# A change to a kernel

A Trainium2 kernel in Tile. Each change is traced through the code before it is run; then its result is given, and at the end why.

## The inputs

From the reference program:

~~~python
kernel_name = 'mk_seq_preln_d1_jaxref_r2_0b256b'
~~~

The reference program's inputs, by name, type and shape:

~~~text
L0_attn_x: float32 [8, 2048, 512]
L0_attn_A_log: float32 [512, 16]
L0_attn_D: float32 [512]
L0_attn_x_proj_w: float32 [96, 512]
L0_attn_dt_proj_w: float32 [512, 64]
L0_attn_dt_proj_b: float32 [512]
L0_ffn_weight_q: int8 [512, 512]
L0_ffn_weight_scale: float32 [512]
L0_ffn_bias: float32 [512]
~~~

## The kernel

This version passes the check below.

~~~python
from contextlib import ExitStack
import concourse.bass as bass
import concourse.tile as tile
from concourse import mybir
from concourse.bass import ds, ts
from concourse.masks import make_identity
from concourse._compat import with_exitstack
F32 = mybir.dt.float32
BF16 = mybir.dt.bfloat16
I8 = mybir.dt.int8
I32 = mybir.dt.int32
AF = mybir.ActivationFunctionType
ALU = mybir.AluOpType
AX = mybir.AxisListType
P = 128
T = 512
LN_EPS = 1e-05
Q_EPS = 1e-06
ROUND = 12582912.0
DIAG_STATES = [1, 4, 9, 13]
PREP_AT = dict(
    stats=(-19, -17, -15, -13),
    aggregate=(-18, -16, -14, -12),
    rstd=-11,
    norm=(5, 6, 7, 8),
    xnt_pe=(10, 12, 14, 16),
    xnt_act=(11, 13, 15, 17),
    xp_pe=(18, 19, 20, 22),
    xp_act=23,
    bt_pe=24,
    bt_act=25,
    dt_pe=(27, 29, 31, 33),
    softplus=(28, 30, 32, 34),
    dlt_pe=(36, 38, 40, 42),
    du=(37, 39, 41, 43),
)
POST_AT = dict(
    load=(0, 6),
    residual=(8, 10, 12, 13),
    stats=(15, 18, 20, 22),
    aggregate=(16, 19, 21, 23),
    rstd=23,
    norm=(29, 31, 33, 34),
    amax=(33, 36),
    scales=37,
    inverses=41,
    add_bias=(39, 43),
    rnd=(46, 47, 48, 49),
    q_pe=(50, 53, 59, 65),
    q_act=(52, 55, 61, 67),
    o_pe=(56, 62, 68, 71),
    o_out=(58, 64, 70, 73),
    add_x1=(65, 74),
    store=(71, 80),
)
LATE_AT = dict(
    load=(0, 6),
    residual=(8, 10, 12, 13),
    stats=(15, 18, 20, 22),
    aggregate=(16, 19, 21, 23),
    rstd=23,
    norm=(25, 27, 29, 30),
    amax=(28, 31),
    scales=33,
    inverses=36,
    add_bias=(35, 39),
    rnd=(37, 38, 39, 40),
    q_pe=(38, 41, 47, 53),
    q_act=(40, 43, 49, 55),
    o_pe=(44, 50, 56, 59),
    o_out=(46, 52, 58, 61),
    add_x1=(53, 61),
    store=(60, 66),
)
SKIP_AT = (45, 47, 49, 51)
EXP_NONE = (28, 29, 30, 31, 32, 33, 34)
EXP_TWO = (23, 25, 35, 36, 37, 39, 41)
@with_exitstack
def kernel_body(
    ctx: ExitStack,
    tc: tile.TileContext,
    x: bass.AP,
    a_log: bass.AP,
    d_skip: bass.AP,
    xproj_t: bass.AP,
    dtproj_t: bass.AP,
    dt_b: bass.AP,
    wq_t: bass.AP,
    w_scale: bass.AP,
    bias: bass.AP,
    out: bass.AP,
):
    nc = tc.nc
    B, L, DM = x.shape
    N = a_log.shape[1]
    R = dtproj_t.shape[0]
    E = xproj_t.shape[1]
    OUT = w_scale.shape[0]
    ND = DM // P
    NT = T // P
    G = 4
    NG = N // G
    NPAIR = N // 2
    CPB = L // T
    NCHUNK = B * CPB
    assert OUT == T == DM
    xf = x.flatten_outer_dims().rearrange("(k c p) d -> k p c d", p=P, c=NT)
    of = out.flatten_outer_dims()
    const = ctx.enter_context(tc.tile_pool(name="const", bufs=1))
    xpool = ctx.enter_context(tc.tile_pool(name="xp", bufs=3))
    chan = ctx.enter_context(tc.tile_pool(name="chan", bufs=2))
    bcp = ctx.enter_context(tc.tile_pool(name="bc", bufs=3))
    work = ctx.enter_context(tc.tile_pool(name="work", bufs=2))
    small = ctx.enter_context(tc.tile_pool(name="small", bufs=6))
    dram = ctx.enter_context(tc.tile_pool(name="dram", bufs=2, space=bass.MemoryType.DRAM))
    diagd = ctx.enter_context(tc.tile_pool(name="diagd", bufs=1, space=bass.MemoryType.DRAM))
    ps_y = ctx.enter_context(tc.tile_pool(name="ps_y", bufs=1, space=bass.MemoryType.PSUM))
    ps_b = ctx.enter_context(tc.tile_pool(name="ps_b", bufs=3, space=bass.MemoryType.PSUM))
    ps_m = ctx.enter_context(tc.tile_pool(name="ps_m", bufs=1, space=bass.MemoryType.PSUM))
    pin = tc.keep_in_program_order
    xn = {}
    def load_x(k):
        t = xpool.tile([P, NT, DM], F32, tag="x", name=f"x_{k}")
        pin(nc.sync.dma_start(out=t, in_=xf[k]))
        xn[k] = t
    x_0 = xpool.tile([P, NT, DM], F32, tag="x", name="x_0")
    for i in range(NT):
        pin(nc.sync.dma_start(out=x_0[:, i, :], in_=xf[0][:, i, :]))
    xn[0] = x_0
    ident = const.tile([P, P], F32, name="ident")
    make_identity(nc, ident)
    alog_sb = const.tile([P, ND, N], F32, name="alog_sb")
    pin(nc.scalar.dma_start(out=alog_sb, in_=a_log.rearrange("(c p) n -> p c n", p=P)))
    xproj_sb = const.tile([P, ND, E], F32, name="xproj_sb")
    pin(nc.scalar.dma_start(out=xproj_sb, in_=xproj_t.rearrange("(c p) e -> p c e", p=P)))
    dtproj_sb = const.tile([P, DM], F32, name="dtproj_sb")
    pin(nc.gpsimd.memset(dtproj_sb, 0.0))
    pin(nc.scalar.dma_start(out=dtproj_sb[:R], in_=dtproj_t))
    xp = const.tile([P, T], F32, name="xp")
    pin(nc.gpsimd.memset(xp, 0.0))
    dtb_sb = const.tile([P, ND], F32, name="dtb_sb")
    pin(nc.scalar.dma_start(out=dtb_sb, in_=dt_b.rearrange("(c p) -> p c", p=P)))
    dsk_sb = const.tile([P, ND], F32, name="dsk_sb")
    pin(nc.scalar.dma_start(out=dsk_sb, in_=d_skip.rearrange("(c p) -> p c", p=P)))
    if NCHUNK > 1:
        load_x(1)
    wq_i32 = work.tile([P, ND, OUT // 4], I32, tag="hc", bufs=3, name="wq_i32")
    pin(nc.sync.dma_start(out=wq_i32, in_=wq_t.rearrange("(c p) o -> p c o", p=P)))
    nhalf = const.tile([P, NT], F32, name="nhalf")
    pin(nc.gpsimd.memset(nhalf, -0.5))
    zeros = work.tile([P, T], F32, tag="hc", bufs=3, name="zeros")
    pin(nc.vector.memset(zeros, 0.0))
    a_exp = const.tile([P, ND, N], F32, name="a_exp")
    pin(nc.scalar.activation(a_exp, alog_sb, AF.Exp))
    warm = small.tile([P, NT], F32, tag="warm", bufs=1, name="warm")
    pin(nc.scalar.activation(warm, nhalf, AF.Softplus))
    a_neg = const.tile([P, ND, N], F32, name="a_neg")
    diag_d = const.tile([P, ND, P], F32, name="diag_d")
    wq_sb = const.tile([P, ND, OUT], BF16, name="wq_sb")
    ws_b = const.tile([P, OUT], F32, name="ws_b")
    bias_b = const.tile([P, OUT], F32, name="bias_b")
    state = [const.tile([P, ND], F32, name=f"state_{n}") for n in range(N)]
    DIAG = DIAG_STATES
    dg_dram = [diagd.tile([len(DIAG), P, NT, P], F32, name=f"dg_{j}") for j in range(2)]
    def is_diag(k, n):
        return n in DIAG or (k == 0 and n == 0)
    def zero_diagonals(j):
        for i in range(len(DIAG)):
            pin(nc.sync.dma_start(out=dg_dram[j][i], in_=zeros.rearrange("p (i t) -> p i t", t=P)))
    def late_constants():
        pin(nc.vector.tensor_scalar(a_neg, a_exp, -1.0, None, ALU.mult))
    def gpsimd_constants():
        for d in range(ND):
            pin(
                nc.gpsimd.tensor_scalar(
                    diag_d[:, d, :], ident, dsk_sb[:, d : d + 1], None, ALU.mult
                )
            )
        pin(nc.gpsimd.tensor_copy(wq_sb, wq_i32.bitcast(I8)))
    SLOTS = N * ND
    xn_t, delta, b_t = {}, {}, {}
    cts, bcs = {}, {}
    sts = {}
    mvs, nmrs, rstds, x1, zs, qts = {}, {}, {}, {}, {}, {}
    das, pbs, bts, hs, hcs, ys = {}, {}, {}, {}, {}, {}
    def stats(key, i, n, src):
        if i == 0:
            mvs[key] = small.tile([P, n, 2], F32, tag=f"mv{n}", name=f"mv_{key}")
        st = small.tile([P, 6], F32, tag="st", name=f"st_{key}_{i}")
        pin(nc.vector.bn_stats(st, src))
        sts[key, i] = st
    def aggregate(key, i):
        pin(nc.vector.bn_aggr(mvs[key][:, i, :], sts.pop((key, i))))
    def rstd_of(key, n):
        ve = small.tile([P, n], F32, tag="ve", name=f"ve_{key}")
        pin(nc.gpsimd.tensor_scalar(ve, mvs[key][:, :, 1], LN_EPS, None, ALU.add))
        rstd = small.tile([P, n], F32, tag="rstd", name=f"rstd_{key}")
        pin(nc.gpsimd.tensor_tensor(rstd, ve, nhalf[:, :n], ALU.pow))
        nm = small.tile([P, n], F32, tag="nm", name=f"nm_{key}")
        pin(nc.gpsimd.tensor_scalar(nm, mvs.pop(key)[:, :, 0], -1.0, None, ALU.mult))
        nmr = small.tile([P, n], F32, tag="nmr", name=f"nmr_{key}")
        pin(nc.gpsimd.tensor_tensor(nmr, nm, rstd, ALU.mult))
        nmrs[key], rstds[key] = nmr, rstd
    def store_diagonals(k):
        dg = dg_dram[k % 2]
        for j, n in enumerate(DIAG):
            pin(
                nc.sync.dma_start(
                    out=bass.AP(
                        tensor=dg.tensor,
                        offset=dg.offset + j * P * NT * P,
                        ap=[[NT * P + 1, P], [P, NT]],
                    ),
                    in_=b_t[k][:, :, n],
                )
            )
    def misc(name):
        return ps_m.tile([P, T], F32, tag="ps", name=name)
    def prep(k):
        key = f"a{k}"
        st = {}
        def norm(i):
            pin(
                nc.scalar.activation(
                    xn[k][:, i, :],
                    xn[k][:, i, :],
                    AF.Identity,
                    bias=nmrs[key][:, i : i + 1],
                    scale=rstds[key][:, i : i + 1],
                )
            )
        def xnt_pe(d):
            pt = misc(f"pxn_{k}_{d}")
            for i in range(NT):
                pin(nc.tensor.transpose(pt[:, ts(i, P)], xn[k][:, i, ts(d, P)], ident))
            st["pt", d] = pt
        def xnt_act(d):
            if d == 0:
                xn_t[k] = chan.tile([P, ND, T], F32, tag="xnT", name=f"xnT_{k}")
            pin(nc.scalar.copy(xn_t[k][:, d, :], st.pop(("pt", d))))
        def xp_pe(d):
            if d == 0:
                st["pp"] = misc(f"pxp_{k}")
            pin(
                nc.tensor.matmul(
                    st["pp"][:E],
                    lhsT=xproj_sb[:, d, :],
                    rhs=xn_t[k][:, d, :],
                    start=(d == 0),
                    stop=(d == ND - 1),
                )
            )
        def xp_act():
            pin(nc.scalar.copy(xp[:E], st.pop("pp")[:E]))
            bc = dram.tile([N, T], F32, tag="bc", name=f"bc_{k}")
            pin(nc.sync.dma_start(out=bc, in_=xp[R + N : E]))
            bcs[k] = bc
        def bt_pe():
            pt = misc(f"pbt_{k}")
            for i in range(NT):
                pin(
                    nc.tensor.transpose(
                        pt[:, ds(i * E, E)], xp[:E, ts(i, P)], ident[:E, :E]
                    )
                )
            st["pbt"] = pt
        def bt_act():
            t = chan.tile([P, NT, N], F32, tag="BT", name=f"BT_{k}")
            pin(
                nc.scalar.copy(
                    t, st.pop("pbt")[:, : NT * E].rearrange("p (i e) -> p i e", e=E)[:, :, R : R + N]
                )
            )
            b_t[k] = t
            store_diagonals(k)
        def dt_pe(d):
            pd = misc(f"pdt_{k}_{d}")
            pin(
                nc.tensor.matmul(
                    pd, lhsT=dtproj_sb[:, ts(d, P)], rhs=xp, start=True, stop=True
                )
            )
            st["pd", d] = pd
        def softplus(d):
            if d == 0:
                delta[k] = chan.tile([P, ND, T], F32, tag="delta", name=f"delta_{k}")
            pin(
                nc.scalar.activation(
                    delta[k][:, d, :], st.pop(("pd", d)), AF.Softplus, bias=dtb_sb[:, d : d + 1]
                )
            )
        def dlt_pe(i):
            pt = misc(f"pdl_{k}_{i}")
            for d in range(ND):
                pin(nc.tensor.transpose(pt[:, ts(d, P)], delta[k][:, d, ts(i, P)], ident))
            st["pdl", i] = pt
        def du(i):
            t = xn[k][:, i, :]
            pin(nc.vector.tensor_tensor(t, st.pop(("pdl", i)), t, ALU.mult))
        at = PREP_AT
        each = dict(
            stats=lambda i: stats(key, i, NT, xn[k][:, i, :]),
            aggregate=lambda i: aggregate(key, i),
            norm=norm,
            xnt_pe=xnt_pe,
            xnt_act=xnt_act,
            xp_pe=xp_pe,
            dt_pe=dt_pe,
            softplus=softplus,
            dlt_pe=dlt_pe,
            du=du,
        )
        once = dict(rstd=lambda: rstd_of(key, NT), xp_act=xp_act, bt_pe=bt_pe, bt_act=bt_act)
        steps = []
        for name, step in each.items():
            for i, slot in enumerate(at[name]):
                steps.append((slot, lambda step=step, i=i: step(i)))
        for name, step in once.items():
            steps.append((at[name], step))
        return sorted(steps, key=lambda at: at[0])
    def prep_first(second):
        x = xn[0]
        mv = small.tile([P, NT, 2], F32, tag=f"mv{NT}", name="mv_0")
        ve = small.tile([P, NT], F32, tag="ve", name="ve_0")
        rstd = small.tile([P, NT], F32, tag="rstd", name="rstd_0")
        nmr = small.tile([P, NT], F32, tag="nmr", name="nmr_0")
        xnt = chan.tile([P, ND, T], F32, tag="xnT", name="xnT_0")
        xn_t[0] = xnt
        dl = chan.tile([P, ND, T], F32, tag="delta", name="delta_0")
        delta[0] = dl
        bt = chan.tile([P, NT, N], F32, tag="BT", name="BT_0")
        b_t[0] = bt
        pts, pps = {}, {}
        def measure(i):
            st = small.tile([P, 6], F32, tag="st", name=f"st_0_{i}")
            pin(nc.vector.bn_stats(st, x[:, i, :]))
            pin(nc.vector.bn_aggr(mv[:, i, :], st))
            one = slice(i, i + 1)
            pin(nc.vector.tensor_scalar(ve[:, one], mv[:, i, 1:2], LN_EPS, None, ALU.add))
            pin(nc.gpsimd.tensor_tensor(rstd[:, one], ve[:, one], nhalf[:, one], ALU.pow))
        def norm(i):
            one = slice(i, i + 1)
            pin(
                nc.vector.tensor_scalar(
                    nmr[:, one], mv[:, i, 0:1], -1.0, rstd[:, one], ALU.mult, ALU.mult
                )
            )
            pin(
                nc.scalar.activation(
                    x[:, i, :], x[:, i, :], AF.Identity, bias=nmr[:, one], scale=rstd[:, one]
                )
            )
        def turn(i):
            pt = ps_b.tile([P, T], F32, tag="b", name=f"pxn_0_{i}")
            for d in range(ND):
                pin(nc.tensor.transpose(pt[:, ts(d, P)], x[:, i, ts(d, P)], ident))
            pts[i] = pt
        def turned(i):
            pin(
                nc.scalar.copy(
                    xnt[:, :, ts(i, P)], pts.pop(i).rearrange("p (d t) -> p d t", t=P)
                )
            )
        def project(i):
            pp = misc(f"pxp_0_{i}")
            for d in range(ND):
                pin(
                    nc.tensor.matmul(
                        pp[:E, :P],
                        lhsT=xproj_sb[:, d, :],
                        rhs=xnt[:, d, ts(i, P)],
                        start=(d == 0),
                        stop=(d == ND - 1),
                    )
                )
            pin(nc.vector.tensor_copy(xp[:E, ts(i, P)], pp[:E, :P]))
        def dt(i):
            for d in range(ND):
                if i == 0:
                    pps[d] = ps_y.tile([P, T], F32, tag=f"y{d}", name=f"pdt_0_{d}")
                pin(
                    nc.tensor.matmul(
                        pps[d][:, ts(i, P)],
                        lhsT=dtproj_sb[:, ts(d, P)],
                        rhs=xp[:, ts(i, P)],
                        start=True,
                        stop=True,
                    )
                )
        pw = misc("pwarm")
        for _ in range(9):
            pin(nc.tensor.matmul(pw[:, :P], lhsT=ident, rhs=ident, start=True, stop=True))
        measure(0)
        measure(1)
        norm(0)
        turn(0)
        measure(2)
        norm(1)
        turn(1)
        turned(0)
        measure(3)
        norm(2)
        turn(2)
        turned(1)
        late_constants()
        norm(3)
        project(0)
        turn(3)
        turned(2)
        turned(3)
        project(1)
        dt(0)
        project(2)
        dt(1)
        project(3)
        dt(2)
        bc = dram.tile([N, T], F32, tag="bc", name="bc_0")
        pin(nc.sync.dma_start(out=bc, in_=xp[R + N : E]))
        bcs[0] = bc
        for step in second[:4]:
            step()
        dt(3)
        pbt = ps_b.tile([P, T], F32, tag="b", name="pbt_0")
        for i in range(NT):
            pin(nc.tensor.transpose(pbt[:, ds(i * E, E)], xp[:E, ts(i, P)], ident[:E, :E]))
        pin(
            nc.vector.tensor_copy(
                bt, pbt[:, : NT * E].rearrange("p (i e) -> p i e", e=E)[:, :, R : R + N]
            )
        )
        load_c(0)
        for s in range(2):
            bts[s] = work.tile([P, NT, P], F32, tag="dg", bufs=2, name=f"dg_0_{s}")
            for i in range(NT):
                pin(
                    nc.gpsimd.tensor_scalar(
                        bts[s][:, i, :], ident, bt[:, i, s : s + 1], None, ALU.mult
                    )
                )
        for d in range(ND):
            pin(
                nc.scalar.activation(
                    dl[:, d, :], pps[d], AF.Softplus, bias=dtb_sb[:, d : d + 1]
                )
            )
            pt = ps_b.tile([P, T], F32, tag="b", name=f"pdl_0_{d}")
            for i in range(NT):
                pin(nc.tensor.transpose(pt[:, ts(i, P)], dl[:, d, ts(i, P)], ident))
            t = x[:, :, ts(d, P)]
            pin(nc.vector.tensor_tensor(t, pt.rearrange("p (i d) -> p i d", d=P), t, ALU.mult))
            if d in (1, 2):
                b_pe(d - 1)
        for step in second[4:]:
            step()
        gpsimd_constants()
        zero_diagonals(0)
        store_diagonals(0)
        pin(nc.sync.dma_start(out=ws_b, in_=w_scale.partition_broadcast(P)))
        pin(nc.sync.dma_start(out=bias_b, in_=bias.partition_broadcast(P)))
        zero_diagonals(1)
    def post(k):
        key = f"f{k}"
        st = {}
        def load(j):
            t = work.tile([P, 2, DM], F32, tag="x1", bufs=3, name=f"x1_{k}_{j}")
            pin(nc.sync.dma_start(out=t, in_=xf[k][:, ds(2 * j, 2), :]))
            x1[k, j] = t
        def x1_of(i):
            return x1[k, i // 2][:, i % 2, :]
        def residual(i):
            pin(nc.vector.tensor_tensor(x1_of(i), ys.pop((k, i)), x1_of(i), ALU.add))
        def norm(i):
            if i == 0:
                zs[k] = work.tile([P, NT, DM], F32, tag="z", bufs=1, name=f"z_{k}")
            pin(
                nc.scalar.activation(
                    zs[k][:, i, :],
                    x1_of(i),
                    AF.Identity,
                    bias=nmrs[key][:, i : i + 1],
                    scale=rstds[key][:, i : i + 1],
                )
            )
        def add_bias(j):
            t = x1[k, j]
            b = bias_b.unsqueeze(1).to_broadcast([P, 2, OUT])
            pin(nc.gpsimd.tensor_tensor(t, t, b, ALU.add))
        def amax(j):
            if j == 0:
                st["am"] = small.tile([P, NT], F32, tag="am", name=f"am_{k}")
            two = slice(2 * j, 2 * j + 2)
            pin(
                nc.vector.tensor_reduce(
                    st["am"][:, two], zs[k][:, two, :], AX.X, ALU.max, apply_absolute_value=True
                )
            )
        def scales():
            xs = small.tile([P, NT], F32, tag="xs", name=f"xs_{k}")
            pin(nc.gpsimd.tensor_scalar(xs, st["am"], Q_EPS, 1.0 / 127.0, ALU.max, ALU.mult))
            st["xs"] = xs
        def inverses():
            rs = small.tile([P, NT], F32, tag="rs", name=f"rs_{k}")
            pin(nc.vector.reciprocal(rs, st["xs"]))
            st["rs"] = rs
        def rnd(i):
            z = zs[k][:, i, :]
            pin(nc.scalar.activation(z, z, AF.Copy, bias=ROUND, scale=st["rs"][:, i : i + 1]))
        def q_pe(i):
            pz = misc(f"pz_{k}_{i}")
            for d in range(ND):
                pin(nc.tensor.transpose(pz[:, ts(d, P)], zs[k][:, i, ts(d, P)], ident))
            st["pz", i] = pz
        def q_act(i):
            qt = work.tile([P, ND, P], BF16, tag="qT", name=f"qT_{k}_{i}")
            pin(
                nc.scalar.activation(
                    qt, st.pop(("pz", i)).rearrange("p (d t) -> p d t", t=P), AF.Copy, bias=-ROUND
                )
            )
            qts[i] = qt
        def o_pe(i):
            po = misc(f"po_{k}_{i}")
            qt = qts.pop(i)
            for d in range(ND):
                pin(
                    nc.tensor.matmul(
                        po, lhsT=qt[:, d, :], rhs=wq_sb[:, d, :], start=(d == 0), stop=(d == ND - 1)
                    )
                )
            st["po", i] = po
        def o_out(i):
            pin(
                nc.vector.scalar_tensor_tensor(
                    zs[k][:, i, :],
                    st.pop(("po", i)),
                    st["xs"][:, i : i + 1],
                    ws_b,
                    ALU.mult,
                    ALU.mult,
                )
            )
        def add_x1(j):
            o = zs[k][:, ds(2 * j, 2), :]
            pin(nc.gpsimd.tensor_tensor(o, o, x1.pop((k, j)), ALU.add))
        def store(j):
            pin(
                nc.sync.dma_start(
                    out=of[ds(k * T + 2 * j * P, 2 * P), :].rearrange("(c p) d -> p c d", p=P),
                    in_=zs[k][:, ds(2 * j, 2), :],
                )
            )
        at = POST_AT if k < NCHUNK - 2 else LATE_AT
        each = dict(
            residual=residual,
            stats=lambda i: stats(key, i, NT, x1_of(i)),
            aggregate=lambda i: aggregate(key, i),
            norm=norm,
            rnd=rnd,
            q_pe=q_pe,
            q_act=q_act,
            o_pe=o_pe,
            o_out=o_out,
        )
        pair = dict(load=load, amax=amax, add_bias=add_bias, add_x1=add_x1, store=store)
        once = dict(rstd=lambda: rstd_of(key, NT), scales=scales, inverses=inverses)
        steps = []
        for name, step in (each | pair).items():
            for i, slot in enumerate(at[name]):
                steps.append((slot, lambda step=step, i=i: step(i)))
        for name, step in once.items():
            steps.append((at[name], step))
        return sorted(steps, key=lambda at: at[0])
    LAST = NCHUNK * N
    def exp_unit(u):
        s, d = divmod(u, ND)
        if s >= LAST:
            return
        k, n = divmod(s, N)
        t = work.tile([P, T], F32, tag="da", bufs=10, name=f"da_{k}_{n}_{d}")
        pin(nc.scalar.activation(t, delta[k][:, d, :], AF.Exp, scale=a_neg[:, d, n : n + 1]))
        das[u] = t
    def bt_piece(s, i):
        if s >= LAST:
            return
        k, n = divmod(s, N)
        if is_diag(k, n):
            if i == 0:
                bts[s] = work.tile([P, NT, P], F32, tag="dg", bufs=2, name=f"dg_{k}_{n}")
                pin(nc.sync.dma_start(out=bts[s], in_=dg_dram[k % 2][DIAG.index(n)]))
            return
        if i == 0:
            bts[s] = work.tile([P, NT, DM], F32, tag="bT", bufs=3, name=f"bT_{k}_{n}")
        pin(
            nc.scalar.activation(
                bts[s][:, i, :], xn[k][:, i, :], AF.Copy, scale=b_t[k][:, i, n : n + 1]
            )
        )
    def b_pe(u):
        s, d = divmod(u, ND)
        if s >= LAST:
            return
        k, n = divmod(s, N)
        pb = ps_b.tile([P, T], F32, tag="b", name=f"pb_{k}_{n}_{d}")
        for i in range(NT):
            if is_diag(k, n):
                pin(
                    nc.tensor.matmul(
                        pb[:, ts(i, P)],
                        lhsT=xn[k][:, i, ts(d, P)],
                        rhs=bts[s][:, i, :],
                        start=True,
                        stop=True,
                    )
                )
            else:
                pin(nc.tensor.transpose(pb[:, ts(i, P)], bts[s][:, i, ts(d, P)], ident))
        pbs[u] = pb
    def scan(u):
        s, d = divmod(u, ND)
        k, n = divmod(s, N)
        if d == 0:
            hs[s] = work.tile([P, ND, T], F32, tag="h", bufs=3, name=f"h_{k}_{n}")
        pin(
            nc.vector.tensor_tensor_scan(
                hs[s][:, d, :],
                das.pop(u),
                pbs.pop(u),
                0.0 if k % CPB == 0 else state[n][:, d : d + 1],
                ALU.mult,
                ALU.add,
            )
        )
    def load_c(s):
        if s >= LAST:
            return
        k, n = divmod(s, N)
        t = bcp.tile([P, 2, T], F32, tag="c", name=f"c_{k}_{n}")
        pin(nc.sync.dma_start(out=t, in_=bcs[k][ds(n, 2), :].partition_broadcast(P)))
        cts[s // 2] = t
    def c_mult(s):
        if s < 0 or s >= LAST - 1:
            return
        k, n = divmod(s, N)
        h = hs.pop(s)
        if k % CPB != CPB - 1:
            pin(nc.gpsimd.tensor_copy(state[n], h[:, :, T - 1]))
        hc = work.tile([P, ND, T], F32, tag="hc", bufs=3, name=f"hc_{k}_{n}")
        c = cts[s // 2][:, n % 2, :]
        pin(nc.gpsimd.tensor_tensor(hc, h, c.unsqueeze(1).to_broadcast([P, ND, T]), ALU.mult))
        hcs[s] = hc
    def y_pe(s, i):
        if s < 0 or s >= LAST - 1:
            return
        k, n = divmod(s, N)
        if n == 0:
            y = ps_y.tile([P, DM], F32, tag=f"y{i}", name=f"y_{k}_{i}")
            ys[k, i] = y
        y = ys[k, i]
        for d in range(ND):
            pin(
                nc.tensor.matmul(
                    y[:, ts(d, P)],
                    lhsT=hcs[s][:, d, ts(i, P)],
                    rhs=ident,
                    is_transpose=True,
                    start=(n == 0 and d == 0),
                    stop=(n == N - 1 and d == ND - 1),
                    skip_group_check=True,
                )
            )
    def skip_pe(k, i):
        for d in range(ND):
            pin(
                nc.tensor.matmul(
                    ys[k, i][:, ts(d, P)],
                    lhsT=xn_t[k][:, d, ts(i, P)],
                    rhs=diag_d[:, d, :],
                    start=False,
                    stop=False,
                    skip_group_check=True,
                )
            )
    def finish():
        k, s = NCHUNK - 1, LAST - 1
        h = hs.pop(s)
        hc = work.tile([P, ND, T], F32, tag="hc", bufs=3, name=f"hc_{k}_{N - 1}")
        c = cts[s // 2][:, (N - 1) % 2, :]
        for d in range(ND):
            pin(nc.vector.tensor_tensor(hc[:, d, :], h[:, d, :], c, ALU.mult))
            for i in range(NT):
                pin(
                    nc.tensor.matmul(
                        ys[k, i][:, ts(d, P)],
                        lhsT=hc[:, d, ts(i, P)],
                        rhs=ident,
                        is_transpose=True,
                        start=False,
                        stop=(d == ND - 1),
                        skip_group_check=True,
                    )
                )
        mv = small.tile([P, NT, 2], F32, tag=f"mv{NT}", name="mv_last")
        am = small.tile([P, NT], F32, tag="am", name="am_last")
        xs = small.tile([P, NT], F32, tag="xs", name="xs_last")
        rs = small.tile([P, NT], F32, tag="rs", name="rs_last")
        ve = small.tile([P, NT], F32, tag="ve", name="ve_last")
        rstd = small.tile([P, NT], F32, tag="rstd", name="rstd_last")
        nmr = small.tile([P, NT], F32, tag="nmr", name="nmr_last")
        z_all = work.tile([P, NT, DM], F32, tag="z", bufs=1, name="z_last")
        def x1_of(i):
            return x1[k, i // 2][:, i % 2, :]
        def measure(i):
            one = slice(i, i + 1)
            t = x1_of(i)
            pin(nc.vector.tensor_tensor(t, ys.pop((k, i)), t, ALU.add))
            st = small.tile([P, 6], F32, tag="st", name=f"st_last_{i}")
            pin(nc.vector.bn_stats(st, t))
            pin(nc.vector.bn_aggr(mv[:, i, :], st))
            pin(nc.vector.tensor_scalar(ve[:, one], mv[:, i, 1:2], LN_EPS, None, ALU.add))
            pin(nc.gpsimd.tensor_tensor(rstd[:, one], ve[:, one], nhalf[:, one], ALU.pow))
        def norm(i):
            one = slice(i, i + 1)
            pin(
                nc.vector.tensor_scalar(
                    nmr[:, one], mv[:, i, 0:1], -1.0, rstd[:, one], ALU.mult, ALU.mult
                )
            )
            pin(
                nc.scalar.activation(
                    z_all[:, i, :], x1_of(i), AF.Identity, bias=nmr[:, one], scale=rstd[:, one]
                )
            )
        def quantise(i):
            one = slice(i, i + 1)
            z = z_all[:, i, :]
            pin(
                nc.vector.tensor_reduce(
                    am[:, one], z, AX.X, ALU.max, apply_absolute_value=True
                )
            )
            pin(
                nc.vector.tensor_scalar(
                    xs[:, one], am[:, one], Q_EPS, 1.0 / 127.0, ALU.max, ALU.mult
                )
            )
            pin(nc.vector.reciprocal(rs[:, one], xs[:, one]))
            pin(nc.scalar.activation(z, z, AF.Copy, bias=ROUND, scale=rs[:, one]))
            pin(nc.gpsimd.tensor_tensor(x1_of(i), x1_of(i), bias_b, ALU.add))
            pz = ps_b.tile([P, T], F32, tag="b", name=f"pz_last_{i}")
            for d in range(ND):
                pin(nc.tensor.transpose(pz[:, ts(d, P)], z[:, ts(d, P)], ident))
            qt = work.tile([P, ND, P], BF16, tag="qT", name=f"qT_last_{i}")
            pin(
                nc.scalar.activation(
                    qt, pz.rearrange("p (d t) -> p d t", t=P), AF.Copy, bias=-ROUND
                )
            )
            po = ps_y.tile([P, T], F32, tag=f"y{i}", name=f"po_last_{i}")
            for d in range(ND):
                pin(
                    nc.tensor.matmul(
                        po, lhsT=qt[:, d, :], rhs=wq_sb[:, d, :], start=(d == 0), stop=(d == ND - 1)
                    )
                )
            return po
        def output(i, po):
            o = z_all[:, i, :]
            pin(
                nc.vector.scalar_tensor_tensor(
                    o, po, xs[:, i : i + 1], ws_b, ALU.mult, ALU.mult
                )
            )
            adder = nc.vector if i == NT - 1 else nc.gpsimd
            pin(adder.tensor_tensor(o, o, x1_of(i), ALU.add))
            pin(nc.sync.dma_start(out=of[ds(k * T + i * P, P), :], in_=o))
        pos = {}
        measure(0)
        measure(1)
        norm(0)
        measure(2)
        norm(1)
        pos[0] = quantise(0)
        measure(3)
        norm(2)
        pos[1] = quantise(1)
        norm(3)
        pos[2] = quantise(2)
        output(0, pos[0])
        pos[3] = quantise(3)
        for i in range(1, NT):
            output(i, pos[i])
    todo = [[] for _ in range((NCHUNK + 2) * SLOTS)]
    def plan(first, steps):
        for slot, step in steps:
            todo[first + slot].append(step)
    prep_of = [prep(k) for k in range(NCHUNK)]
    prep_first([step for slot, step in prep_of[1] if slot < 0] if NCHUNK > 1 else [])
    ahead = 7
    for u in range(ahead):
        exp_unit(u)
    for k in range(NCHUNK):
        plan(k * SLOTS, [(SKIP_AT[i], lambda k=k, i=i: skip_pe(k, i)) for i in range(NT)])
        if k < NCHUNK - 1:
            plan((k + 1) * SLOTS, post(k))
        if k + 1 < NCHUNK:
            plan(k * SLOTS, [at for at in prep_of[k + 1] if at[0] >= 0 or k > 0])
    for u in range(NCHUNK * SLOTS + 11):
        k, slot = divmod(u, SLOTS)
        s, d = divmod(u, ND)
        if d == 0:
            c_mult(s - 1)
            if s % 2 == 0:
                load_c(s + 2)
        for _ in range(0 if slot in EXP_NONE else 2 if slot in EXP_TWO else 1):
            exp_unit(ahead)
            ahead += 1
        if k < NCHUNK:
            bt_piece(s + 2, d)
            b_pe(u + 2)
            scan(u)
        y_pe(*divmod(u - 11, ND))
        for step in todo[u]:
            step()
        if slot == 2 and k + 2 < NCHUNK:
            load_x(k + 2)
        if k == NCHUNK - 1 and slot in (55, 62):
            j = (55, 62).index(slot)
            t = work.tile([P, 2, DM], F32, tag="x1", bufs=3, name=f"x1_{k}_{j}")
            pin(nc.sync.dma_start(out=t, in_=xf[k][:, ds(2 * j, 2), :]))
            x1[k, j] = t
    finish()
_OUT = "out_0_dram"
def kernel(
    L0_attn_x,
    L0_attn_A_log,
    L0_attn_D,
    L0_attn_x_proj_w,
    L0_attn_dt_proj_w,
    L0_attn_dt_proj_b,
    L0_ffn_weight_q,
    L0_ffn_weight_scale,
    L0_ffn_bias,
):
    import numpy as _np
    import concourse.bacc as _bacc
    from concourse.bass_utils import run_bass_kernel_spmd as _run
    given = {
        "x": _np.asarray(L0_attn_x),
        "a_log": _np.asarray(L0_attn_A_log),
        "d_skip": _np.asarray(L0_attn_D),
        "xproj_t": _np.asarray(L0_attn_x_proj_w).T,
        "dtproj_t": _np.asarray(L0_attn_dt_proj_w).T,
        "dt_b": _np.asarray(L0_attn_dt_proj_b),
        "wq_t": _np.ascontiguousarray(_np.asarray(L0_ffn_weight_q).T).view(_np.int32),
        "w_scale": _np.asarray(L0_ffn_weight_scale),
        "bias": _np.asarray(L0_ffn_bias),
    }
    nc = _bacc.Bacc("TRN2", target_bir_lowering=False, num_devices=1)
    arrays, args = {}, []
    for name, a in given.items():
        a = _np.ascontiguousarray(a)
        arrays[f"in_{name}_dram"] = a
        args.append(
            nc.dram_tensor(
                f"in_{name}_dram", a.shape, mybir.dt.from_np(a.dtype), kind="ExternalInput"
            ).ap()
        )
    shape = given["x"].shape
    args.append(nc.dram_tensor(_OUT, shape, F32, kind="ExternalOutput").ap())
    with tile.TileContext(nc) as tc:
        kernel_body(tc, *args)
    r = _run(nc, [arrays], core_ids=[0])
    return r.results[0][_OUT]
~~~

## The check

Each version is built for the chip and then run in the instruction-level simulator with its race detector on. The run must end, and the outputs must be finite and agree with the reference within bounds. A version can fail by a data race, a semaphore race, a deadlock, NaN or inf, wrong values, a read of memory that it has not written, or a refusal by the build. The simulator fills memory that was never written with NaN and refuses most reads of bytes that still belong to an earlier tile. Tile gives a tile its slot at its first write; tiles of one tag take their slots in the order in which the code first writes them, while other ready work may be reordered; a deadlock over slots is found when the kernel is built. The race detector takes semaphore waits and drains, with what follows from them, as order. Queue order serves between TensorE's matmuls and transposes, except in the row-tile case below; on another engine it does not order a compute instruction's write after an earlier compute instruction's read, whatever the distance. It also counts as data races, when nothing orders them, two engines on one PSUM bank and 32-partition quadrant, reads included; two matmuls from different row tiles of one tiling mode into one bank and quadrant; and two Pool instructions in which different Q7 cores both read or both write the same 16 partitions, the cores being counted from each operand's start partition. A wait on an engine's compute instruction covers its earlier compute instructions. Most reads of SBUF or PSUM bytes last written under another tensor's name are refused, padding included.

## Change 1, to the kernel above

~~~diff
--- before.py
+++ after.py
@@ -13,6 +13,7 @@
 ALU = mybir.AluOpType
 AX = mybir.AxisListType
 P = 128
+HALF = 64
 T = 512
 LN_EPS = 1e-05
 Q_EPS = 1e-06
@@ -649,25 +650,29 @@
         pin(nc.gpsimd.tensor_tensor(hc, h, c.unsqueeze(1).to_broadcast([P, ND, T]), ALU.mult))
         hcs[s] = hc
     def y_pe(s, i):
-        if s < 0 or s >= LAST - 1:
-            return
-        k, n = divmod(s, N)
-        if n == 0:
-            y = ps_y.tile([P, DM], F32, tag=f"y{i}", name=f"y_{k}_{i}")
-            ys[k, i] = y
-        y = ys[k, i]
+        pairs = []
+        if 0 <= s < LAST - 1:
+            pairs.append((s, i, 0))
+        sb, ib = (s, i - 1) if i > 0 else (s - 1, NT - 1)
+        if 0 <= sb < LAST - 1:
+            pairs.append((sb, ib, 1))
         for d in range(ND):
-            pin(
-                nc.tensor.matmul(
-                    y[:, ts(d, P)],
-                    lhsT=hcs[s][:, d, ts(i, P)],
-                    rhs=ident,
-                    is_transpose=True,
-                    start=(n == 0 and d == 0),
-                    stop=(n == N - 1 and d == ND - 1),
-                    skip_group_check=True,
-                )
-            )
+            for s, i, half in pairs:
+                k, n = divmod(s, N)
+                if n == 0 and d == 0 and half == 0:
+                    ys[k, i] = ps_y.tile([P, DM], F32, tag=f"y{i}", name=f"y_{k}_{i}")
+                rows = ds(half * HALF, HALF)
+                pin(
+                    nc.tensor.matmul(
+                        ys[k, i][:, ds(d * P + half * HALF, HALF)],
+                        lhsT=hcs[s][rows, d, ts(i, P)],
+                        rhs=ident[rows, rows],
+                        is_transpose=True,
+                        start=(n == 0 and d == 0 and half == 0),
+                        stop=(n == N - 1 and d == ND - 1 and half == 1),
+                        skip_group_check=True,
+                    )
+                )
     def skip_pe(k, i):
         for d in range(ND):
             pin(
~~~

### Trace

1. The diff, hunk by hunk.
- Hunk 1 adds `HALF = 64`.
- Hunk 2 rewrites `y_pe`. Each 128x128 transposing matmul becomes two: 64 partitions of `hcs[s]` against `ident[rows, rows]`, writing 64 columns of `ys[k, i]`. Half 0 of pair (s, i) issues in its own call, half 1 in the next call. It touches PSUM tags `y0`..`y3` (pool `ps_y`, `bufs=1`), SBUF tag `hc` (`bufs=3`), `ident`, and the start and stop flags. No manual semaphores are involved.

2. Shapes. `assert OUT == T == DM` gives DM = 512, ND = 4, NT = 4. `DIAG_STATES` reaches 13 and the slots 55 and 62 exist, which fits N = 16 and SLOTS = 64. `ys[k, i]` is [128, 512] fp32, 2 KiB per partition, one bank. Half 0 reads partitions 0-63 of `hc` and of `ident`; half 1 reads partitions 64-127 of both, with `ident[64:128, 64:128]` an identity block. Both operands start at the same partition, 0 or 64, so the row tile is legal. The output spans 128 partitions from 0 and 64 columns. Channel d*128+half*64+j lands at column `d * P + half * HALF + j`, the same place as before. `make_identity` and `c_mult` write all these bytes earlier.

3. Calls by hand, with `y_pe(*divmod(u - 11, ND))`.
- u=10: (-1, 3). First pair rejected; sb = -1 rejected.
- u=11: (0, 0). pairs = [(0,0,0)]; sb = -1 rejected. Four half-0 matmuls go into y0, row tile 0 only.
- u=12: (0, 1). pairs = [(0,1,0), (0,0,1)]. The d loop alternates y1 (row tile 0) and y0 (row tile 64).
- u=15: (1, 0). pairs = [(1,0,0), (0,3,1)]: y0 row tile 0, y3 row tile 64.
- Last trip: u = NCHUNK*64+10 gives u-11 = 4*LAST-1, so (LAST-1, 3), and both pairs are rejected. Three trips earlier, (LAST-1, 0) gives sb = LAST-2, ib = 3, which is accepted. Every half 1 up to state LAST-2 is issued before `finish()`.
`for s, i, half in pairs` rebinds `s` and `i` only after `pairs` is built, which is harmless.

4. Accumulation bits. Does the single `start` cover both halves? The Trainium skill, "PSUM — Partial Sum Buffer", states that a first matmul clears the written bits of the whole bank over the quadrants it writes, and that later matmuls overwrite where the bit is clear. `start=(n == 0 and d == 0 and half == 0)` writes 128 partitions, so all four quadrants of bank y_i are cleared. The n=0 half-1 matmuls arrive one call later, find clear bits and overwrite. An fp32 transpose sets its bits, so n=1 adds. The values are preserved provided that the writes land in order.

5. Delay against readers. Half 1 of (n=15, i) of chunk k issues at u = 11+64k+60+i+1, that is slot 8+i of chunk k+1: slots 8, 9, 10, 11. `residual=(8, 10, 12, 13)` runs in `todo[u]`, after `y_pe` in the same trip. For i=0 the last write and `ys.pop((k, 0))` share slot 8, with the write first. The others have a margin of 1, 2 and 2 slots. The next tile of tag y_i is first written at slot 11+i (11, 12, 13, 14), after residuals at 8, 10, 12, 13, as in the unchanged timing. No key is popped early.

6. The `hc` slots. Does the longer life of `hcs[s]` starve the three slots? `c_mult(s - 1)` writes hc of state s at u = 4s+4. The last read moves from u = 4s+14 to 4s+15. State s+3 reuses the slot at u = 4s+16, at the top of that trip. The read at 4s+15 comes before it in program order, so the release precedes the claim and no cycle forms. In `finish()` the new `hc` needs the slot of LAST-4, long released.

7. Row tiles inside one call. Do the alternating halves share a bank? The pairs are tags y_i and y_(i-1 mod 4), two live tiles, and two live tiles do not share a bank. The order within a call is A0 B0 A1 B1 A2 B2 A3 B3, with A in row tile 0 and B in row tile 64. Inside a call each bank sees one row tile only, so this suspicion closes.

8. Row tiles across calls. Call u=11 writes y0 from row tile 0. Call u=12 writes y0 from row tile 64, on all 128 partitions, so on all four quadrants. Both are 64-row matmuls, the same tiling mode. The Trainium skill, "PSUM — Partial Sum Buffer", states that different row tiles may not use one bank together, that software has to synchronise them, and that disjoint columns do not help. Tile gives two TensorE instructions queue order only, and the check refuses queue order across row tiles. `pin` fixes issue order, not completion. An order therefore needs an explicit drain or a TensorE wait that covers the completion of the last half-0 matmul A3 of u=11.

9. Search for such a wait between u=11 and u=12. TensorE issues `b_pe(14)` in between, and `xnt_pe` for chunk 1 at slot 12 comes after `y_pe`.
- `b_pe(14)` takes a `ps_b` slot (`bufs=3`) last used by pb 11, so it waits on `scan(11)`.
- `scan(11)` waited on `b_pe(11)`, issued at u=9, before the y0 half-0 matmuls. That chain covers TensorE only up to u=9.
- The matmuls of u=12 read `hcs[0]`, written at u=4 and already waited for at u=11.
- The `bts` producer on ScalarE does not depend on `y_pe(0, 0)`.
Nothing on these paths follows A3 of u=11. The four full-array `b_pe` instructions separate the two writes in the queue, but they carry no wait that covers A3 of u=11. Whether a change of tiling mode itself drains the array, the Trainium skill does not say. The detector's stated rule counts the pair by row tile, mode, bank and quadrant, and only waits and drains order it.

10. Later trips. The reverse direction, half 1 of (0,0) at u=12 against half 0 of (1,0) at u=15, has the chain `b_pe(15)` at u=13, `scan(15)`, then `b_pe(18)` at u=16, which is one trip late. The earlier chain, `b_pe(14)` to `scan(14)` to `b_pe(17)` at u=15, covers TensorE only up to before `y_pe` at u=12. The same unordered pattern recurs on every state and every bank. `skip_pe` and `finish()` use full 128-row tiles and follow in queue order.

11. Weighing. Shapes, flags, slot counts and reader timing hold in steps 2 to 7, so a build refusal, deadlock or wrong value is not expected from them. The remaining fault is the pair of matmuls from row tiles 0 and 64 writing bank y0 at u=11 and u=12 with no semaphore chain between them, present on every schedule and met in the first chunk. The forecast is a data race on a PSUM bank. The residual chance of a pass rests on the intervening full-array matmuls being counted as order.

Verdict before the run: it fails with a data race (chance of passing: 25 in 100).

### Result

The version failed with a data race.

~~~text
PsumBankConflict: PSUM bank conflict (core 0): PE WRITE(y_0_0_502) and the earlier PE WRITE(y_0_0_502) both use PSUM bank 0, partitions 0-31, and nothing orders them: the earlier instruction is PE instruction #141 and engine PE is only synchronized with PE instructions through #125. PSUM collision: two Tensor Engine matmuls from different row tiles (stationary operands at SBUF partitions 0 and 64, tiling mode 64x128) write the same PSUM bank quadrant (partitions 0-127 and 0-127) without ordering. The PE array runs different row tiles of one tiling mode concurrently; on trn2 this is NRT error 1004 (PSUM_COLLISION) at 4 or more fp32 columns per matmul and silently wrong sums at 1-2 columns.
Prior Instruction I-506 :  PE Matmult out=[dt.float32@y_0_0_502_set+384:[[512, 128], [1, 64]]] in=[dt.float32@ident_91_set:[[128, 64], [1, 64]], dt.float32@hc_0_0_413_set+1536:[[2048, 64], [1, 128]]] start_tensor_calc=False stop_tensor_calc=False is_transpose=True tile_size=(64, 128) tile_position=(0, 0) 
Current Instruction I-525 :  PE Matmult out=[dt.float32@y_0_0_502_set+64:[[512, 128], [1, 64]]] in=[dt.float32@ident_91_set+8256:[[128, 64], [1, 64]], dt.float32@hc_0_0_413_set+131072:[[2048, 64], [1, 128]]] start_tensor_calc=False stop_tensor_calc=False is_transpose=True tile_size=(64, 128) tile_position=(64, 0) 
~~~

## Trying a fix

Steps 8 to 10 already found this. Offset 384 in `y_0_0` is A3, row tile (0, 0); offset 64 is B0, row tile (64, 0), both mode 64x128. PE instruction #141 lies beyond the synchronized #125. Each bank therefore needs one row tile only, across all calls.

~~~diff
--- before.py
+++ after.py
@@ -38,5 +38,5 @@
 POST_AT = dict(
     load=(0, 6),
-    residual=(8, 10, 12, 13),
+    residual=(8, 10, 12, 12),
     stats=(15, 18, 20, 22),
     aggregate=(16, 19, 21, 23),
@@ -57,5 +57,5 @@
 LATE_AT = dict(
     load=(0, 6),
-    residual=(8, 10, 12, 13),
+    residual=(8, 10, 12, 12),
     stats=(15, 18, 20, 22),
     aggregate=(16, 19, 21, 23),
@@ -470,5 +470,5 @@
             return x1[k, i // 2][:, i % 2, :]
         def residual(i):
-            pin(nc.vector.tensor_tensor(x1_of(i), ys.pop((k, i)), x1_of(i), ALU.add))
+            add_y(k, i, x1_of(i))
         def norm(i):
             if i == 0:
@@ -650,25 +650,29 @@
         pin(nc.gpsimd.tensor_tensor(hc, h, c.unsqueeze(1).to_broadcast([P, ND, T]), ALU.mult))
         hcs[s] = hc
+    def add_y(k, i, t):
+        for half in range(2):
+            cols = t.rearrange("p (d c) -> p d c", c=P)[:, :, ds(half * HALF, HALF)]
+            y = ys[k, i // 2, half][:, i % 2, :, :]
+            pin(nc.vector.tensor_tensor(cols, y, cols, ALU.add))
     def y_pe(s, i):
-        pairs = []
-        if 0 <= s < LAST - 1:
-            pairs.append((s, i, 0))
-        sb, ib = (s, i - 1) if i > 0 else (s - 1, NT - 1)
-        if 0 <= sb < LAST - 1:
-            pairs.append((sb, ib, 1))
+        if s < 0 or s >= LAST - 1:
+            return
+        k, n = divmod(s, N)
+        if n == 0 and i % 2 == 0:
+            for half in range(2):
+                ys[k, i // 2, half] = ps_y.tile(
+                    [P, 2, ND, HALF], F32, tag=f"y{i + half}", name=f"y_{k}_{i // 2}_{half}"
+                )
         for d in range(ND):
-            for s, i, half in pairs:
-                k, n = divmod(s, N)
-                if n == 0 and d == 0 and half == 0:
-                    ys[k, i] = ps_y.tile([P, DM], F32, tag=f"y{i}", name=f"y_{k}_{i}")
+            for half in range(2):
                 rows = ds(half * HALF, HALF)
                 pin(
                     nc.tensor.matmul(
-                        ys[k, i][:, ds(d * P + half * HALF, HALF)],
+                        ys[k, i // 2, half][:, i % 2, d, :],
                         lhsT=hcs[s][rows, d, ts(i, P)],
                         rhs=ident[rows, rows],
                         is_transpose=True,
-                        start=(n == 0 and d == 0 and half == 0),
-                        stop=(n == N - 1 and d == ND - 1 and half == 1),
+                        start=(n == 0 and d == 0 and i % 2 == 0),
+                        stop=(n == N - 1 and d == ND - 1),
                         skip_group_check=True,
                     )
@@ -676,14 +680,15 @@
     def skip_pe(k, i):
         for d in range(ND):
-            pin(
-                nc.tensor.matmul(
-                    ys[k, i][:, ts(d, P)],
-                    lhsT=xn_t[k][:, d, ts(i, P)],
-                    rhs=diag_d[:, d, :],
-                    start=False,
-                    stop=False,
-                    skip_group_check=True,
-                )
-            )
+            for half in range(2):
+                pin(
+                    nc.tensor.matmul(
+                        ys[k, i // 2, half][:, i % 2, d, :],
+                        lhsT=xn_t[k][:, d, ts(i, P)],
+                        rhs=diag_d[:, d, ds(half * HALF, HALF)],
+                        start=False,
+                        stop=False,
+                        skip_group_check=True,
+                    )
+                )
     def finish():
         k, s = NCHUNK - 1, LAST - 1
@@ -694,15 +699,17 @@
             pin(nc.vector.tensor_tensor(hc[:, d, :], h[:, d, :], c, ALU.mult))
             for i in range(NT):
-                pin(
-                    nc.tensor.matmul(
-                        ys[k, i][:, ts(d, P)],
-                        lhsT=hc[:, d, ts(i, P)],
-                        rhs=ident,
-                        is_transpose=True,
-                        start=False,
-                        stop=(d == ND - 1),
-                        skip_group_check=True,
-                    )
-                )
+                for half in range(2):
+                    rows = ds(half * HALF, HALF)
+                    pin(
+                        nc.tensor.matmul(
+                            ys[k, i // 2, half][:, i % 2, d, :],
+                            lhsT=hc[rows, d, ts(i, P)],
+                            rhs=ident[rows, rows],
+                            is_transpose=True,
+                            start=False,
+                            stop=(d == ND - 1),
+                            skip_group_check=True,
+                        )
+                    )
         mv = small.tile([P, NT, 2], F32, tag=f"mv{NT}", name="mv_last")
         am = small.tile([P, NT], F32, tag="am", name="am_last")
@@ -718,5 +725,5 @@
             one = slice(i, i + 1)
             t = x1_of(i)
-            pin(nc.vector.tensor_tensor(t, ys.pop((k, i)), t, ALU.add))
+            add_y(k, i, t)
             st = small.tile([P, 6], F32, tag="st", name=f"st_last_{i}")
             pin(nc.vector.bn_stats(st, t))
~~~

Each `ps_y` bank now holds one channel half of two token tiles, so it meets only row tile 0 or 64, besides full-array work. Four banks still suffice. One start per bank clears it for both token tiles. The last residual moves to slot 12, before the bank's reuse at slot 13. New risks are the strided vector adds, the shared bank's start bits and a change of tiling mode at `skip_pe`. They look small, so a pass is likely. Chance of passing: 86 in 100.

The patched version passed the check.

The pass confirms that separate banks close the reported conflict; the patched version was not run on a chip. The patch cures the fault and keeps the 64-row halves side by side, but gives up the one-call delay and splits each residual add in two. "Each bank therefore needs one row tile only" is too strong: a TensorE wait or drain that covers the completion of the earlier write would also serve. The move to slot 12 was not tested alone.

## Why change 1 failed

The message and the Trainium skill, "PSUM — Partial Sum Buffer", agree: different row tiles of one mode sharing a bank and quadrant need software synchronisation. The original `y_pe` used all 128 rows, one row tile, so queue order sufficed.

The fault is likely real on a chip too (not run), since the skill reports error 1004 for such overlap. On the final trips `b_pe` issues nothing and only two matmuls separate such pairs.

The trace in hindsight. Steps 8 and 9 decided it: they named the reported pair. Step 9's chain fits the last synchronized instruction: counting back four each for `y_pe(0, 0)`, `b_pe(13)`, `xnt_pe` at slot 10 and `b_pe(12)` lands on the end of `b_pe(11)`.

Step 10 is false, for the reverse direction that it discusses, in "The same unordered pattern recurs on every state and every bank". Its own example, u=12 against u=15, is ordered (not run): `xnt_pe` at slot 14 needs the single `ps_m` slot, freed by `xnt_act` at slot 13, which waits on `xnt_pe` at slot 12, issued after `y_pe` of u=12.

The first result settles step 9's doubt for the checker: intervening full-array matmuls do not count as order between two row tiles. N = 16 in step 2 was inferred. The failing run did not reach what step 10 says of `skip_pe`; the patched version keeps `skip_pe` at full height on banks that 64-row tiles write, and passed. No second fault showed.

To carry over. When a change splits a matmul into row tiles, such as 64-row halves, list for each PSUM bank which row tiles write it, across calls as well as within one. Two row tiles of one tiling mode on a bank and quadrant need separate banks or quadrants, or a TensorE wait or drain that covers the completion of the earlier write.
